# A change to a kernel

A Trainium2 kernel in raw Bass. Each change is traced through the code before it is run; then its result is given, and at the end why.

## The inputs

From the reference program:

~~~python
kernel_name = 'mk_macaron_d1_jaxref_r8_d97eaf'
_drawn_inputs = setup_inputs
def setup_inputs(seed: int=0):
    np.random.seed(seed)
    _w = jnp.asarray
    def _L0_attn_setup():
        import jax, jax.numpy as jnp
        import numpy as np
        HIDDEN = 128
        TILE = 128
        key = jax.random.key(seed)
        ks = jax.random.split(key, 9)
        B, S, D = (2, 512, HIDDEN)
        s = 1.0 / np.sqrt(D)
        return {'batch': jax.random.normal(ks[0], (B, S, D), jnp.float32), 'Wq': jax.random.normal(ks[1], (D, D), jnp.float32) * s, 'bq': jax.random.normal(ks[2], (D,), jnp.float32) * 0.01, 'Wk': jax.random.normal(ks[3], (D, D), jnp.float32) * s, 'bk': jax.random.normal(ks[4], (D,), jnp.float32) * 0.01, 'Wv': jax.random.normal(ks[5], (D, D), jnp.float32) * s, 'bv': jax.random.normal(ks[6], (D,), jnp.float32) * 0.01, 'Wo': jax.random.normal(ks[7], (D, D), jnp.float32) * s, 'bo': jax.random.normal(ks[8], (D,), jnp.float32) * 0.01}
    _L0_attn_in = _L0_attn_setup()
    def _L0_ffn_setup():
        import jax, jax.numpy as jnp
        import numpy as np
        TOP_K = 2
        E = 8
        D = 128
        F = 256
        B, S = (2, 128)
        key = jax.random.key(seed)
        ks = jax.random.split(key, 8)
        sc = 0.02
        return {'x_bsD': jax.random.normal(ks[0], (B, S, D), dtype=jnp.float32), 'router_DE': jax.random.normal(ks[1], (D, E), dtype=jnp.float32) * sc, 'w_in_shared_FD': jax.random.normal(ks[2], (F, D), dtype=jnp.float32) * sc, 'w_out_shared_DF': jax.random.normal(ks[3], (D, F), dtype=jnp.float32) * sc, 'w_swiglu_FD': jax.random.normal(ks[4], (F, D), dtype=jnp.float32) * sc, 'w_in_eDF': jax.random.normal(ks[5], (E, D, F), dtype=jnp.float32) * sc, 'w_swiglu_eDF': jax.random.normal(ks[6], (E, D, F), dtype=jnp.float32) * sc, 'w_out_eFD': jax.random.normal(ks[7], (E, F, D), dtype=jnp.float32) * sc}
    _L0_ffn_in = _L0_ffn_setup()
    _d = {'L0_attn_batch': _L0_attn_in['batch'], 'L0_attn_Wq': _L0_attn_in['Wq'], 'L0_attn_bq': _L0_attn_in['bq'], 'L0_attn_Wk': _L0_attn_in['Wk'], 'L0_attn_bk': _L0_attn_in['bk'], 'L0_attn_Wv': _L0_attn_in['Wv'], 'L0_attn_bv': _L0_attn_in['bv'], 'L0_attn_Wo': _L0_attn_in['Wo'], 'L0_attn_bo': _L0_attn_in['bo'], 'L0_ffn_router_DE': _L0_ffn_in['router_DE'], 'L0_ffn_w_in_shared_FD': _L0_ffn_in['w_in_shared_FD'], 'L0_ffn_w_out_shared_DF': _L0_ffn_in['w_out_shared_DF'], 'L0_ffn_w_swiglu_FD': _L0_ffn_in['w_swiglu_FD'], 'L0_ffn_w_in_eDF': _L0_ffn_in['w_in_eDF'], 'L0_ffn_w_swiglu_eDF': _L0_ffn_in['w_swiglu_eDF'], 'L0_ffn_w_out_eFD': _L0_ffn_in['w_out_eFD']}
    _x0 = _d['L0_attn_batch']
    _d['L0_attn_batch'] = jax.random.normal(jax.random.fold_in(jax.random.key(seed), 1), (16, 512, 128), dtype=_x0.dtype)
    del _x0
    return _d
def setup_inputs(seed=0):
    import zlib
    import numpy as np
    out = dict(_drawn_inputs(seed))
    spreads = {}
    factors = {'L0_attn_bq': 8.0,
     'L0_attn_bk': 8.0,
     'L0_attn_bv': 5.242,
     'L0_attn_bo': 5.433,
     'L0_ffn_router_DE': 8.0,
     'L0_ffn_w_in_shared_FD': 6.836,
     'L0_ffn_w_out_shared_DF': 6.76,
     'L0_ffn_w_swiglu_FD': 6.826,
     'L0_ffn_w_in_eDF': 8.0,
     'L0_ffn_w_swiglu_eDF': 8.0,
     'L0_ffn_w_out_eFD': 8.0}
    for name, (base, spread) in spreads.items():
        noise = np.random.default_rng([zlib.crc32(name.encode()), seed]).standard_normal(out[name].shape)
        drawn = base * np.exp(spread * noise) if base else spread * noise
        out[name] = jnp.asarray(drawn.astype(out[name].dtype))
    for name, factor in factors.items():
        out[name] = (out[name] * factor).astype(out[name].dtype)
    return out
~~~

## The kernel

This version passes the check below. Parts that the changes do not touch are left out, as marked.

~~~python
from contextlib import ExitStack
import concourse.bass as bass
from concourse import mybir
F32 = mybir.dt.float32
F32R = mybir.dt.float32r
BF16 = mybir.dt.bfloat16
I32 = mybir.dt.int32
U32 = mybir.dt.uint32
ACT = mybir.ActivationFunctionType
ALU = mybir.AluOpType
AXX = mybir.AxisListType.X
P = 128
BT = 4
TOPK = 2
# ... lines 15 to 32 left out
        self.before = self.base + self.n
# ... lines 34 to 37 left out
class At:
    def __init__(self, i, buf, uses, total):
        self.i, self.buf, self.uses = i, buf, uses
        self.live = not isinstance(i, int) or 0 <= i < total
# ... lines 42 to 57 left out
def due(count):
    return not isinstance(count, int) or count > 0
def macaron(nc, batch, wq, bq, wk, bk, wv, bv, wo, bo, router, w_in_sh, w_out_sh, w_sw_sh,
            w_in_e, w_sw_e, w_out_e, out):
    B, S, D = batch.shape
# ... lines 63 to 65 left out
    NB = T // BT
# ... lines 67 to 69 left out
    assert D == P and S == W and FC == 2 and E == 8
    CAP = N + P
    SLOTS = 8
    NT = -(-(TOPK * T + E - 1) // SLOTS) * SLOTS
    DUMMY = 8
    assert NT - TOPK * T <= DUMMY
    ROW = D + 1
    PADS = TOPK * N
    SCALE = float(D) ** -0.5
# ... lines 79 to 81 left out
    results = nc.dram_tensor("results", [PADS + (E + DUMMY) * P, D], F32).ap()
    results_t = results[0:PADS, :].rearrange("(k t p) d -> p k t d", k=TOPK, p=P)
    with ExitStack() as ctx:
# ... lines 85 to 91 left out
        X = sb("X", [P, T, D])
# ... lines 93 to 97 left out
        WOE = sb("WOE", [P, E * FC * D])
        SHH = sb("SHH", [P, 2 * F], F32R)
        SHL = sb("SHL", [P, 2 * F], F32R)
        WOS = sb("WOS", [P, FC, D])
        WT4 = sb("WT4", [P, 4, D])
# ... lines 103 to 105 left out
        bias_row = sb("bias_row", [1, 2, D])
        one_row = sb("one_row", [1, P])
        ident = sb("ident", [P, P])
        before = sb("before", [P, P], BF16)
# ... lines 110 to 112 left out
        dest = sb("dest", [P, TOPK, T], I32)
# ... lines 114 to 127 left out
        XN = sb("XN", [P, 2, BT, D])
# ... lines 129 to 136 left out
        TNH = sb("TNH", [P, 2, BT, TOPK])
        GATE = sb("GATE", [P, 2, BT, TOPK])
        HOT = sb("HOT", [P, BT, TOPK, E])
        HOTB = sb("HOTB", [P, BT, E], BF16)
        RANK = sb("RANK", [P, BT, E])
        PICK = sb("PICK", [P, BT, TOPK, E])
        POS = sb("POS", [P, 2, BT, TOPK], U32)
        PAY = sb("PAY", [P, 2, TOPK, BT, ROW])
# ... lines 145 to 155 left out
        YO = view(SLOTS * ROW, SLOTS, D)
        SSG = view(0, FC, W)
        SHH_T = view(FC * W, 2, FC * W)
        AN = view(0, BT, D)
# ... lines 160 to 170 left out
        Y2 = sb("Y2", [P, 2, TOPK, BT, D])
        big = sb("big", [P, 2, BT, W])
        V = sb("V", [P, 2, G, D])
# ... lines 174 to 179 left out
        vec = sem("vector_steps")
        act_s = sem("scalar_steps")
        pool_s = sem("pool_steps")
        k = dict((n, sem(n)) for n in (
            "weights_loaded small_loaded prep_transposed prep_read consts table_done pads_written "
            "normed xt_turned xt_copied xt_split scored topped tanh_done picked ranked "
            "rank_read gate_done pay0 pay1 placed up0 up1 silu0 silu1 hid0 hid1 down shared_added "
# ... lines 187 to 192 left out
        scattered = sems("scattered", 2)
# ... lines 194 to 198 left out
        def pool_carry(pool, which, n):
            if due(n):
# ... lines 201 to 213 left out
        wst = view(0, 6, D)
# ... lines 215 to 219 left out
        with nc.Block() as block:
# ... lines 221 to 234 left out
            def _(act):
# ... lines 236 to 240 left out
                for n, w in enumerate((wq, wk, wv, wo)):
                    act.dma_start(XN[:, 0, n, :], w).then_inc(small, 16)
# ... lines 243 to 250 left out
            def _(pool):
# ... lines 252 to 263 left out
                pool.tensor_copy(pad_rows[:, :, D:D + 1].bitcast(I32), ints[:, 0:E].unsqueeze(2)).then_inc(k["consts"], 1)
                st.did(pool.iota(dest[:, :, :], pattern=[[N, TOPK], [P, T]], base=0, channel_multiplier=1))
# ... lines 266 to 280 left out
                st.did(pool.tensor_copy(pad_rows[:, :, D:D + 1].bitcast(I32), ints[:, 0:E].unsqueeze(2)))
                st.settle()
            @block.tensor
            def _(pe):
# ... lines 285 to 288 left out
                for n in range(4):
                    pe.transpose(chunk(bank[1], n), XN[:, 0, n, :], ident[:, :])
# ... lines 291 to 306 left out
        def dve_table(dve, st, ffn):
# ... lines 308 to 318 left out
            st.did(dve.tensor_tensor(tee[:, :, :], upto[:, :, :], tiles.unsqueeze(1).to_broadcast([1, E, E]), ALU.mult))
# ... lines 320 to 323 left out
            st.did(dve.tensor_tensor(tbl, tile_no[:, :].unsqueeze(2).to_broadcast([1, NT, E]),
                                     ends.unsqueeze(1).to_broadcast([1, NT, E]), ALU.is_ge))
# ... lines 326 to 329 left out
            st.did(dve.tensor_tensor(tbl, tbl, tiles.unsqueeze(1).to_broadcast([1, NT, E]), ALU.mult))
            st.settle()
            st.did(dve.tensor_reduce(gone, tbl, AXX, ALU.add))
            st.did(dve.tensor_scalar(expert_of[:, :], ex, float(E - 1), None, ALU.min))
            st.settle()
            st.did(dve.tensor_tensor(row, tile_no[:, :], gone, ALU.subtract))
            st.did(dve.tensor_scalar(ex, ex, float(CAP), None, ALU.mult))
            st.settle()
            st.did(dve.scalar_tensor_tensor(out=row_of[:, :], in0=row, scalar=float(P), in1=ex,
                                            op0=ALU.mult, op1=ALU.add))
            st.signals(dve.tensor_copy(next_row[:, :], region[:, :]), k["table_done"], ffn + 1)
            st.settle()
        def xt_bank(done):
            return bank[3 if done else 0]
        def score_bank(done):
            return bank[1 if done else 7]
        def pe_route(pe, b, done):
            n = done + b.i
            pe.wait_ge(k["normed"], n + 1)
            for j in range(BT):
                mm = pe.transpose(chunk(xt_bank(done), j), XN[:, b.buf, j, :], ident[:, :])
            mm.then_inc(k["xt_turned"], 1)
        def pe_score(pe, b, done):
            n = done + b.i
            pe.wait_ge(k["xt_copied"], n + 1)
            if done and due(n):
                pe.wait_ge(k["rank_read"], n)
            for j in range(BT):
                mm = pe.matmul(score_bank(done)[:, j * E:(j + 1) * E], XT32[:, b.buf, j * P:(j + 1) * P], RT[:, :],
                               start=True, stop=True)
            mm.then_inc(k["scored"], 1)
        def pe_rank(pe, b, done):
            pe.wait_ge(k["picked"], done + b.i + 1)
            rk = bank[1][:, 0:BT * E]
            hot = HOTB[:, :, :].rearrange("p j e -> p (j e)")
            pe.matmul(rk, before[:, :], hot, start=True, stop=False)
            for s in range(1, BT):
                pe.matmul(rk[:, s * E:], ones[:, :], hot[:, 0:(BT - s) * E], start=False, stop=(s == BT - 1))
            tot = bank[1][:, BT * E:(BT + 1) * E]
            for j in range(BT):
                mm = pe.matmul(tot, ones[:, :], hot[:, j * E:(j + 1) * E], start=(j == 0), stop=(j == BT - 1))
            mm.then_inc(k["ranked"], 1)
        def act_copy_xt(act, b, done):
            n = done + b.i
            act.wait_ge(k["xt_turned"], n + 1)
            if done:
                act.wait_ge(k["xt_split"], n - 1)
            act.activation(XT32[:, b.buf, :], xt_bank(done)[:, :], ACT.Copy).then_inc(k["xt_copied"], 1)
        def act_gates(act, b, done):
            n = done + b.i
            act.wait_ge(k["topped"], n + 1)
            act.activation(TNH[:, b.buf, :, :], TOP[:, b.buf, :, 0:TOPK], ACT.Tanh, scale=0.5)\
               .then_inc(k["tanh_done"], 1)
        def act_payload(act, b, done):
            n = done + b.i
            act.wait_ge(k["gate_done"], n + 1)
            if due(BT * TOPK * 16 * (done // 2 + b.uses)):
                act.wait_ge(scattered[b.buf], BT * TOPK * 16 * (done // 2 + b.uses))
            for j in range(BT):
                ins = act.activation(PAY[:, b.buf, 1, j, 0:D], XN[:, b.buf, j, :], ACT.Copy,
                                     scale=GATE[:, b.buf, j, 1:2])
            ins.then_inc(k["pay1"], 1)
        def dve_moments(dve, st, b, which, sem_, count):
            dve.wait_ge(sem_, count)
            carry(dve, 1 + which)
            for j in range(BT):
                st.did(dve.bn_stats(ST[:, which, j, :], tile_of(X, BT * b.i + j).rearrange("p a d -> p (a d)")))
            return st.mark()
        def dve_mean_var(dve, st, b, which, after, name, done):
            dve.wait_ge(*after)
            carry(dve, 3 + which)
            for j in range(BT):
                ins = dve.bn_aggr(MV[:, which, j, :], ST[:, which, j, :])
            st.signals(ins, k[name], done + b.i + 1)
        def act_std(act, b, which, stats, name, done):
            act.wait_ge(k[stats], done + b.i + 1)
            act.activation(SD[:, which, :], MV[:, which, :, 1], ACT.Sqrt, bias=eps_c[:, :]).then_inc(k[name], 1)
        def dve_rstd(dve, st, b, which, name, done):
            dve.wait_ge(k[name], done + b.i + 1)
            st.did(dve.reciprocal(RST[:, which, :], SD[:, which, :]))
# ... lines 410 to 415 stand in the diff
                                        RST[:, 1, j:j + 1], ALU.subtract, ALU.mult)
            st.signals(ins, k["normed"], n + 1)
        def act_high(act, b):
            act.activation(XTH[:, b.buf, :], xt_bank(0)[:, :], ACT.Copy).then_inc(k["xt_high"], 1)
        def dve_low(dve, st, b):
            dve.wait_ge(k["xt_high"], b.i + 1)
            st.signals(dve.tensor_tensor(XTL[:, b.buf, :], XT32[:, b.buf, :], XTH[:, b.buf, :].bitcast(F32),
                                         ALU.subtract), k["xt_split"], b.i + 1)
        def act_high_kept(act, b):
            act.activation(XTH[:, b.buf, :], cut(XTR, W * b.i, W), ACT.Copy).then_inc(k["xt_high"], 1)
        def dve_low_kept(dve, st, b):
            dve.wait_ge(k["xt_high"], NB + b.i + 1)
            st.signals(dve.tensor_tensor(XTL[:, b.buf, :], cut(XTR, W * b.i, W), XTH[:, b.buf, :].bitcast(F32),
                                         ALU.subtract), k["kept_split"], b.i + 1)
        def dve_top(dve, st, b, done):
            n = done + b.i
            dve.wait_ge(k["scored"], n + 1)
            st.did(dve.tensor_copy(SC[:, :, :].rearrange("p j e -> p (j e)"), score_bank(done)[:, 0:BT * E]))
            st.settle()
            carry(dve)
            for j in range(BT):
                ins = dve.max(TOP[:, b.buf, j, :], SC[:, j, :])
            st.signals(ins, k["topped"], n + 1)
            st.settle()
            carry(dve)
            for j in range(BT):
                st.did(dve.max_index(TOPI[:, j, :], TOP[:, b.buf, j, :], SC[:, j, :]))
            st.settle()
            st.did(dve.tensor_tensor(HOT[:, :, :, :],
                                     TOPI[:, :, 0:TOPK].unsqueeze(3).to_broadcast([P, BT, TOPK, E]),
                                     expert_no[:, :].unsqueeze(1).unsqueeze(1).to_broadcast([P, BT, TOPK, E]),
                                     ALU.is_equal))
            st.settle()
            st.signals(dve.tensor_tensor(HOTB[:, :, :], HOT[:, :, 0, :], HOT[:, :, 1, :], ALU.add), k["picked"], n + 1)
        def dve_payload(dve, st, b, done):
            n = done + b.i
            dve.wait_ge(k["tanh_done"], n + 1)
            if due(BT * TOPK * 16 * (done // 2 + b.uses)):
                dve.wait_ge(scattered[b.buf], BT * TOPK * 16 * (done // 2 + b.uses))
            st.signals(dve.tensor_scalar(GATE[:, b.buf, :, :], TNH[:, b.buf, :, :], 0.5, 0.5, ALU.mult, ALU.add), k["gate_done"], n + 1)
            where = dest[:, :, BT * b.i:BT * b.i + BT] if isinstance(b.i, int) else dest[:, :, ds(BT * b.i, BT)]
            st.did(dve.tensor_copy(PAY[:, b.buf, :, :, D:D + 1].bitcast(I32), where.unsqueeze(3)))
            st.settle()
            for j in range(BT):
                ins = dve.tensor_scalar(PAY[:, b.buf, 0, j, 0:D], XN[:, b.buf, j, :],
                                               GATE[:, b.buf, j, 0:1], None, ALU.mult)
            st.signals(ins, k["pay0"], n + 1)
        def dve_place(dve, st, b, done):
            dve.wait_ge(k["ranked"], done + b.i + 1)
            st.did(dve.tensor_tensor(RANK[:, :, :], bank[1][:, 0:BT * E].rearrange("p (j e) -> p j e", e=E),
                                     next_row[:, :].unsqueeze(1).to_broadcast([P, BT, E]), ALU.add))
            st.settle()
            st.signals(dve.tensor_tensor(next_row[:, :], bank[1][:, BT * E:(BT + 1) * E], next_row[:, :], ALU.add), k["rank_read"], done + b.i + 1)
            st.did(dve.tensor_tensor(PICK[:, :, :, :], HOT[:, :, :, :],
                                     RANK[:, :, :].unsqueeze(2).to_broadcast([P, BT, TOPK, E]), ALU.mult))
            st.settle()
            with nc.allow_low_precision(reason="row numbers: whole, below 2^24"):
                st.signals(dve.tensor_reduce(POS[:, b.buf, :, :], PICK[:, :, :, :], AXX, ALU.add), k["placed"], done + b.i + 1)
        def pool_scatter(pool, b, done):
            n = done + b.i
            pool.wait_ge(k["pay0"], n + 1)
            pool.wait_ge(k["pay1"], n + 1)
            pool.wait_ge(k["placed"], n + 1)
            pool_carry(pool, "carried_s", n)
            for j in range(BT):
                for c in range(TOPK):
                    pool.indirect_dma_start(pairs, bass.IndirectOffsetOnAxis(ap=POS[:, b.buf, j, c:c + 1], axis=0),
                                            PAY[:, b.buf, c, j, :], None).then_inc(scattered[b.buf], 16)
        def pe_shared_up(pe, b, done):
            n = done + b.i
            pe.wait_ge(k["xt_split" if done == 0 else "kept_split"], b.i + 1)
            hi, lo = XTH[:, b.buf, :], XTL[:, b.buf, :]
            for c in range(FC):
                if due(n):
                    pe.wait_ge(k[f"hid{c}"], n)
                for g in range(2):
                    ps = bank[2 + 2 * c + g]
                    w = slice(g * F + c * P, g * F + (c + 1) * P)
                    pe.matmul(ps[:, :], SHL[:, w], hi, start=True, stop=False)
                    pe.matmul(ps[:, :], SHH[:, w], lo, start=False, stop=False)
# ... lines 496 to 502 left out
        def dve_shared_mul(dve, st, b, done):
            n = done + b.i
            for c in range(FC):
                dve.wait_ge(k[f"silu{c}"], n + 1)
                st.signals(dve.tensor_tensor(SHH_T[:, b.buf, c * W:(c + 1) * W], bank[3 + 2 * c][:, :], SSG[:, c, :], ALU.mult), k[f"hid{c}"], n + 1)
        def pe_shared_down(pe, b, done):
            n = done + b.i
            pe.wait_ge(k["hid1"], n + 1)
            if (done or isinstance(n, int)) and due(n):
# ... lines 512 to 517 left out
        def dve_shared_add(dve, st, b, done):
            dve.wait_ge(k["down"], done + b.i + 1)
            st.signals(dve.scalar_tensor_tensor(out=x_block(b), in0=bank[6][:, :].rearrange("p (j d) -> p j d", d=D),
                                            scalar=0.5, in1=x_block(b), op0=ALU.mult, op1=ALU.add), k["shared_added"], done + b.i + 1)
        with nc.Block() as block:
# ... lines 523 to 530 left out
            def _(dve):
                st = Steps(dve, vec, vec_at[0])
                def body(at):
# ... lines 534 to 544 left out
                    if ahead.live:
                        seen = dve_moments(dve, st, ahead, 1, x_loaded[ahead.buf], 16 * (ahead.uses + 1))
# ... lines 547 to 564 left out
            def _(act):
                def body(at):
# ... lines 567 to 573 left out
                    if b.live:
                        act_payload(act, b, 0)
# ... lines 576 to 595 left out
            def _(pool):
                rolled(pool, NB, 0, 0, lambda at: pool_scatter(pool, at(0), 0))
                for s in scattered:
                    pool.wait_ge(s, BT * TOPK * 16 * NB // 2)
        def experts(done):
            first = done == 0
            ffn = 0 if first else 1
            with nc.Block() as block:
                @block.vector
                def _(dve):
                    st = Steps(dve, vec, vec_at[0])
                    def body(at):
                        nx, t, od = at(2), at(0), at(-2)
                        if t.live:
                            dve.wait_ge(k["e_silu"], done + t.i + 1)
                            st.signals(dve.tensor_tensor(H[:, t.buf % 2, :], bank[2 + t.buf % 2][:, F:2 * F],
                                                     SG[:, t.buf % 2, :], ALU.mult), k["e_hid"], done + t.i + 1)
                        if od.live:
                            dve.wait_ge(k["e_down"], done + od.i + 1)
                            if due(16 * (done // SLOTS + od.uses)):
                                dve.wait_ge(y_sent[od.buf], 16 * (done // SLOTS + od.uses))
                            st.signals(dve.tensor_scalar(YO[:, od.buf, :], bank[6 + od.buf % 2][:, 0:D], 0.5, None,
                                                     ALU.mult), k["e_out"], done + od.i + 1)
# ... lines 619 to 625 left out
                def _(pool):
                    def send(at):
# ... lines 628 to 630 left out
                        pool.indirect_dma_start(
                            results, bass.IndirectOffsetOnAxis(ap=XS[:, t.buf, D:D + 1].bitcast(U32), axis=0),
# ... lines 633 to 637 left out
                def _(sp):
# ... lines 639 to 646 left out
                    def load(r):
                        sp.reg_load(rows, row_of[0:1, ds(r * SLOTS, SLOTS)])
                        for u in range(SLOTS):
                            row = sp.snap(rows[u], min_val=0, max_val=E * CAP + (DUMMY - 1) * P)
                            if due((r + done // SLOTS) * 16):
# ... lines 652 to 674 left out
                def _(pe):
# ... lines 676 to 679 left out
                    def body(nx, t, ld, od, up_reg, down_reg, wanted=None):
# ... lines 681 to 693 left out
                        if od.live:
# ... lines 695 to 697 left out
                            for c in range(FC):
                                mm = pe.matmul(bank[6 + od.buf % 2][:, 0:D], HT[:, od.buf % 2, c * P:(c + 1) * P],
                                               WOE[:, ds(e * FC * D + c * D, D)], start=(c == 0), stop=(c == FC - 1))
# ... lines 701 to 707 left out
                        if nx.live:
                            pe.wait_ge(xs_loaded[nx.buf], 16 * (done // SLOTS + nx.uses + 1))
                            pe.transpose(bank[nx.buf % 2][:, 0:P], XS[:, nx.buf, 0:D], ident[:, :])\
# ... lines 711 to 734 left out
        def load_y(sp, b, done):
            if due(done + b.i - 1):
                sp.wait_ge(k["combined"], done + b.i - 1)
            src = results_t[:, :, BT * b.i:BT * b.i + BT, :] if isinstance(b.i, int) else results_t[:, :, ds(BT * b.i, BT), :]
            for c in range(TOPK):
                sp.dma_start(Y2[:, b.buf, c, :, :], src[:, c, :, :]).then_inc(y_loaded[b.buf], 8 * 2)
        def pool_sum(pool, b, done):
            pool.wait_ge(y_loaded[b.buf], 32 * (done // 2 + b.uses + 1))
# ... lines 743 to 751 left out
        with nc.Block() as block:
# ... lines 753 to 756 left out
            def _(dve):
# ... lines 758 to 763 left out
                def normalise(new):
                    for j in range(BT):
                        ins = dve.tensor_scalar(AN[:, j:j + 1, :], tile_of(X, BT * new.i + j),
                                                MV[:, 0, j, 0:1], RST[:, 0, j:j + 1],
                                                ALU.subtract, ALU.mult)
                    st.signals(ins, k["a_normed"], new.i + 1)
                def update(c):
                    dve.wait_ge(k["proj_made"], c.i + 1)
                    st.signals(dve.tensor_tensor(x_block(c), bank[3][:, :].rearrange("p (j d) -> p j d", d=D),
                                                 x_block(c), ALU.add), k["updated"], c.i + 1)
                    return st.mark()
                def weight(b, n, after):
# ... lines 776 to 779 left out
                    elif n == 1:
                        ins = dve.tensor_tensor(R2[:, :, :], R1[:, :, :], sm, ALU.mult)
# ... lines 782 to 787 left out
                    else:
                        ins = dve.tensor_tensor(R2[:, :, :], R1[:, :, :], R4[:, :, :].to_broadcast([P, BT, G]),
                                                ALU.mult)
                    st.did(ins)
                    return st.mark()
                def scale(b, a):
                    e3 = big[:, b.buf, a, :].rearrange("p (g c) -> p g c", c=P)
                    st.signals(dve.tensor_tensor(e3, e3, R2[:, a, :].unsqueeze(2).to_broadcast([P, G, P]),
                                                 ALU.mult), k["scaled"], BT * b.i + (a + 1))
# ... lines 797 to 822 left out
                        dve_payload(dve, st, out, NB)
                        dve_place(dve, st, out, NB)
                    if ahead.live:
                        added = dve_add_results(dve, st, ahead, 0)
                    if b.live:
                        r1 = weight(b, 0, (k["probs_ready"], BT * (b.i + 1)))
                    if upd.live:
                        seen_u = dve_moments(dve, st, upd, 1, *updated)
                    if b.live:
                        r2 = weight(b, 1, r1)
                    if ahead.live:
                        seen = dve_moments(dve, st, ahead, 0, *added)
                    if b.live:
                        r3 = weight(b, 2, r2)
                    if upd.live:
                        dve_mean_var(dve, st, upd, 1, seen_u, "r_stats", NB)
                    if b.live:
                        r3 = weight(b, 3, r3)
                    if ahead.live:
                        dve_mean_var(dve, st, ahead, 0, seen, "a_stats", 0)
                    if b.live:
                        r4 = weight(b, 4, r3)
                        weight(b, 5, r4)
                    if old.live:
                        dve_top(dve, st, old, NB)
                rolled(dve, NB, 2, 4, body, st, 2 * 25)
                dve_table(dve, st, 1)
                vec_at[0] = st.base + st.n
            @block.scalar
            def _(act):
                def exps(b, a):
                    act.wait_ge(k["m_ready"], BT * b.i + (a + 1))
                    for g in range(G):
                        ins = act.activation(big[:, b.buf, a, g * P:(g + 1) * P], chunk(bank[4 + a % 2], g),
                                             ACT.Exp, bias=NM[:, b.buf, a, g:g + 1],
                                             accum_out=SUM[:, b.buf, a, g:g + 1])
                    ins.then_inc(k["probs_ready"], 1)
                def copy_turned(c, g):
                    h = g // 2
                    if g % 2 == 0:
                        act.wait_ge(k["t_even"], 2 * c.i + (h + 1))
                        act.activation(PT[:, 0, :], bank[6][:, :], ACT.Copy).then_inc(k["c_even"], 1)
                    else:
                        act.wait_ge(k["t_odd"], 2 * c.i + (h + 1))
                        act.activation(PT[:, 1, :], bank[7][:, :], ACT.Copy).then_inc(k["c_odd"], 1)
                def body(at):
                    new, b, c, old, out = at(1), at(0), at(-1), at(-3), at(-4)
                    if new.live:
                        act_std(act, new, 0, "a_stats", "a_std", 0)
                    if old.live:
                        act_std(act, old, 1, "r_stats", "r_std", NB)
                    if out.live:
                        act_gates(act, out, NB)
                    if b.live:
                        exps(b, 0)
                        exps(b, 1)
                        act.wait_ge(k["v_made"], b.i + 1)
                        act.activation(V[:, b.buf, :, :].rearrange("p g d -> p (g d)"), bank[0][:, :], ACT.Copy)\
                           .then_inc(k["v_ready"], 1)
                        exps(b, 2)
                    if c.live:
                        copy_turned(c, 0)
                        copy_turned(c, 1)
                    if b.live:
                        exps(b, 3)
                    if c.live:
                        copy_turned(c, 2)
                    if new.live:
                        act.wait_ge(k["a_turned"], new.i + 1)
                        act.activation(AXT, bank[0][:, :], ACT.Copy).then_inc(k["a_copied"], 1)
                    if c.live:
                        copy_turned(c, 3)
                    if new.live:
                        act.wait_ge(k["q_made"], new.i + 1)
                        act.activation(QT, bank[4][:, :], ACT.Identity, bias=bq_s[:, :], scale=SCALE)\
                           .then_inc(k["q_ready"], 1)
                        act.wait_ge(k["k_made"], new.i + 1)
                        act.activation(KT, bank[5][:, :], ACT.Identity, bias=bk_s[:, :]).then_inc(k["k_ready"], 1)
                    if old.live:
                        act_copy_xt(act, old, NB)
# ... lines 903 to 910 stand in the diff
                def score(b, a):
                    if a == 0:
                        pe.wait_ge(k["k_ready"], b.i + 1)
                    if a >= 2:
                        pe.wait_ge(k["probs_ready"], BT * b.i + (a - 1))
                    pe.matmul(bank[4 + a % 2][:, :], QT[:, a * P:(a + 1) * P], KT,
                              start=True, stop=True).then_inc(k["s_made"], 1)
                def turn(c, g):
                    name = ("even", "odd")[g % 2]
                    if g == 0:
                        pe.wait_ge(k["scaled"], BT * (c.i + 1))
                    for a in range(BT):
                        mm = pe.transpose(chunk(bank[6 + g % 2], a), big[:, c.buf, a, g * P:(g + 1) * P],
                                          ident[:, :])
                    mm.then_inc(k["t_" + name], 1)
                def times_values(c, g):
                    name = ("even", "odd")[g % 2]
                    pe.wait_ge(k["c_" + name], 2 * c.i + (g // 2 + 1))
                    pe.matmul(bank[2][:, :], V[:, c.buf, g, :], PT[:, g % 2, :], start=(g == 0),
                              stop=(g == G - 1)).then_inc(k["av_made"], 1)
                def body(at):
                    new, b, c, old, out = at(1), at(0), at(-1), at(-3), at(-4)
                    if b.live:
                        score(b, 2)
                    if c.live:
                        turn(c, 0)
                        turn(c, 1)
                    if b.live:
                        score(b, 3)
                    if new.live:
                        pe.wait_ge(k["a_normed"], new.i + 1)
                        if due(new.i):
                            pe.wait_ge(k["v_ready"], new.i)
                        for j in range(BT):
                            mm = pe.transpose(chunk(bank[0], j), AN[:, j, :], ident[:, :])
                        mm.then_inc(k["a_turned"], 1)
                    if out.live:
                        pe_rank(pe, out, NB)
                    if c.live:
                        times_values(c, 0)
                        turn(c, 2)
                        times_values(c, 1)
                        turn(c, 3)
                    if old.live:
                        pe_route(pe, old, NB)
                    if new.live:
                        pe.wait_ge(k["a_copied"], new.i + 1)
                        if due(BT * new.i - 1):
                            pe.wait_ge(k["probs_ready"], BT * new.i - 1)
                        pe.matmul(bank[4][:, :], WT4[:, 0, :], AXT, start=True, stop=True)\
                          .then_inc(k["q_made"], 1)
                        if due(BT * new.i):
                            pe.wait_ge(k["probs_ready"], BT * new.i)
                        pe.matmul(bank[5][:, :], WT4[:, 1, :], AXT, start=True, stop=True)\
                          .then_inc(k["k_made"], 1)
                    if c.live:
                        times_values(c, 2)
                    if c.live:
                        times_values(c, 3)
                    if old.live:
                        pe_score(pe, old, NB)
                    if new.live:
                        score(new, 0)
                        score(new, 1)
                        for j in range(BT):
                            pe.matmul(chunk(bank[0], j), AXT[:, j * P:(j + 1) * P], WT4[:, 2, :],
                                      start=True, stop=False)
                            mm = pe.matmul(chunk(bank[0], j), one_row[:, :], bias_row[:, 0, :], start=False, stop=True)
                        mm.then_inc(k["v_made"], 1)
                    if c.live:
                        pe.wait_ge(k["ot_ready"], c.i + 1)
                        for j in range(BT):
                            pe.matmul(chunk(bank[3], j), OT[:, j * P:(j + 1) * P], WT4[:, 3, :], start=True, stop=False)
                            mm = pe.matmul(chunk(bank[3], j), one_row[:, :], bias_row[:, 1, :], start=False, stop=True)
                        mm.then_inc(k["proj_made"], 1)
                rolled(pe, NB, 1, 4, body)
            @block.gpsimd
            def _(pool):
                def body(at):
                    ahead, old, out = at(2), at(-3), at(-4)
# ... lines 991 to 996 stand in the diff
                        pool.tensor_copy(cut(XTR, W * old.i, W), XT32[:, old.buf, :]).then_inc(k["xt_split"], 1)
                rolled(pool, NB, 2, 4, body)
                for s in scattered:
                    pool.wait_ge(s, BT * TOPK * 16 * NB)
        experts(NT)
        with nc.Block() as block:
            @block.sync
            def _(sp):
                def body(at):
                    b, old = at(0), at(-2)
                    if b.live:
                        load_y(sp, b, NB)
                    if old.live:
                        sp.wait_ge(k["combined"], NB + old.i + 1)
                        if due(16 * old.uses):
                            sp.wait_ge(stored[old.buf], 16 * old.uses)
                        sp.dma_start(out_t[:, BT * old.i:BT * old.i + BT, :] if isinstance(old.i, int)
                                     else out_t[:, ds(BT * old.i, BT), :], x_block(old)).then_inc(stored[old.buf], 16)
                rolled(sp, NB, 0, 2, body)
                for s in stored:
                    sp.wait_ge(s, 16 * NB // 2)
            @block.gpsimd
            def _(pool):
                rolled(pool, NB, 0, 0, lambda at: pool_sum(pool, at(0), NB))
            @block.tensor
            def _(pe):
                def body(at):
                    new, b = at(1), at(0)
                    if new.live:
                        pe_shared_up(pe, new, NB)
                    if b.live:
                        pe_shared_down(pe, b, NB)
                rolled(pe, NB, 1, 0, body)
            @block.scalar
            def _(act):
                def body(at):
                    nxt, new = at(2), at(1)
                    if nxt.live:
                        act_high_kept(act, nxt)
                    if new.live:
                        act_shared(act, new, NB)
                rolled(act, NB, 2, 0, body)
            @block.vector
            def _(dve):
                st = Steps(dve, vec, vec_at[0])
                def body(at):
                    nxt, new, b = at(2), at(1), at(0)
                    if new.live:
                        dve_shared_mul(dve, st, new, NB)
                    if nxt.live:
                        dve_low_kept(dve, st, nxt)
                    if b.live:
                        dve_shared_add(dve, st, b, NB)
                        dve.wait_ge(k["shared_added"], NB + b.i + 1)
                        dve_add_results(dve, st, b, NB)
                rolled(dve, NB, 2, 0, body, st, 0)
_INS = ["L0_attn_batch", "L0_attn_Wq", "L0_attn_bq", "L0_attn_Wk", "L0_attn_bk", "L0_attn_Wv", "L0_attn_bv",
        "L0_attn_Wo", "L0_attn_bo", "L0_ffn_router_DE", "L0_ffn_w_in_shared_FD", "L0_ffn_w_out_shared_DF",
        "L0_ffn_w_swiglu_FD", "L0_ffn_w_in_eDF", "L0_ffn_w_swiglu_eDF", "L0_ffn_w_out_eFD"]
def kernel(**inputs):
    import numpy as np
    import concourse.bacc as bacc
    from concourse.bass_utils import run_bass_kernel_spmd as run
    nc = bacc.Bacc("TRN2", target_bir_lowering=False, num_devices=1)
    arrays, args = {}, []
    for name in _INS:
        a = np.ascontiguousarray(inputs[name])
        arrays[name] = a
        args.append(nc.dram_tensor(name, a.shape, mybir.dt.from_np(a.dtype), kind="ExternalInput").ap())
    shape = arrays["L0_attn_batch"].shape
    args.append(nc.dram_tensor("out", shape, F32, kind="ExternalOutput").ap())
    macaron(nc, *args)
    r = run(nc, [arrays], core_ids=[0])
    return r.results[0]["out"]
~~~

## The check

Each version is built for the chip and then run in the instruction-level simulator with its race detector on. The run must end, and the outputs must be finite and agree with the reference within bounds. A version can fail by a data race, a semaphore race, a deadlock, NaN or inf, wrong values, a read of memory that it has not written, or a refusal by the build. The simulator fills memory that was never written with NaN and refuses most reads of bytes that still belong to an earlier tile.

## Change 1, to the kernel above

~~~diff
--- before.py
+++ after.py
@@ -410,6 +410,8 @@
             return st.mark()
         def dve_norm(dve, st, b, done):
             n = done + b.i
+            if done:
+                dve.wait_ge(k["pay1"], n - 1)
             for j in range(BT):
                 t = BT * b.i + j
                 ins = dve.tensor_scalar(XN[:, b.buf, j:j + 1, :], tile_of(X, t), MV[:, 1, j, 0:1],
@@ -903,8 +905,6 @@
                     if c.live:
                         act.wait_ge(k["av_made"], 4 * (c.i + 1))
                         act.activation(OT, bank[2][:, :], ACT.Copy).then_inc(k["ot_ready"], 1)
-                    if out.live:
-                        act_payload(act, out, NB)
                 rolled(act, NB, 1, 4, body)
             @block.tensor
             def _(pe):
@@ -991,6 +991,12 @@
                     if ahead.live:
                         pool_sum(pool, ahead, 0)
                     if out.live:
+                        pool.wait_ge(k["gate_done"], NB + out.i + 1)
+                        if due(BT * TOPK * 16 * (NB // 2 + out.uses)):
+                            pool.wait_ge(scattered[out.buf], BT * TOPK * 16 * (NB // 2 + out.uses))
+                        pool.tensor_tensor(PAY[:, out.buf, 1, :, 0:D], XN[:, out.buf, :, :],
+                                           GATE[:, out.buf, :, 1:2].to_broadcast([P, BT, D]), ALU.mult)\
+                            .then_inc(k["pay1"], 1)
                         pool_scatter(pool, out, NB)
                     if old.live:
                         pool.wait_ge(k["xt_copied"], NB + old.i + 1)
~~~

### Trace

1. Hunks in order.
 - `dve_norm`: when `done` is nonzero, the Vector engine waits for `pay1 >= n - 1` before writing `XN[:, b.buf]`.
 - Scalar body: `act_payload(act, out, NB)` goes, and with it the waits on `gate_done` and `scattered[buf]`.
 - Pool body: it gains those two waits and one `tensor_tensor` writing `PAY[:, out.buf, 1, :, 0:D]` from `XN` and `GATE`, incrementing `pay1`, ahead of `pool_scatter`.

2. Sizes. The batch is 16 x 512 tokens, so T = 64 and NB = 16. `XN` is [P,2,4,128], so its slice is [P,4,128]. `PAY` is [P,2,2,4,129], and its slice is [P,4,128] with row step 129. `GATE[:, buf, :, 1:2]` is [P,4,1], broadcast to [P,4,128], as `R4` is broadcast over its last dimension. All are SBUF operands used for an fp32 multiply. The Trainium skill's GPSIMD page bars this engine from PSUM, and none of these operands is there. Legal.

3. Is the value right? The scalar form computed XN times `GATE[..., j, 1:2]` per j; the new one takes the same column for all four j. The slot is c = 1. Same values.

4. Does Pool see `XN` of block n complete? Pool runs `out = at(-4)` one trip after `old = at(-3)` for the same block. In that earlier trip it waited `xt_copied >= NB + i + 1`; Scalar signals this after `xt_turned`, which PE signals after `normed >= n + 1`. `gate_done` then covers `GATE`. Both reads are ordered.

5. Who may overwrite `XN` too early? Previously `act_std(n)` stood behind `act_payload(n-2)` on Scalar, and Vector waited for the std. That chain has gone. Payload n-2 is the (n-1)th `pay1` increment, counting from zero. Values: n = 16 waits 15, n = 17 waits 16, both met by the first phase's 16 increments; n = 18 waits 17, the payload of block 16; n = 31 waits 30, the payload of 29. The count is exact.

6. Can `GATE` be overwritten while Pool reads it? Vector's payload n+2 waits on `scattered[buf]` before its `GATE` write. For block 18, done//2 + uses = 8 + 1 = 9, giving 4*2*16*9 = 1152. Reaching it needs block 16's eight scatters, each issued after `pay1 >= 17`. Closed.

7. PAY hazards. Pool waits on the same `scattered` total, so previous scatters have finished reading. Vector's concurrent writes to `PAY` are column D and c = 0, while Pool writes columns 0:D of c = 1. The row step of 129 makes Pool's span straddle column D without touching it. Byte sets are disjoint. The following scatter waits `pay1 >= n + 1`, a completion signal, as well as `pay0` and `placed`; this also answers the skill's warning that consecutive Pool instructions do not synchronise the cores.

8. Does the new Vector wait close a cycle? At trip t, norm handles t-3 and needs Pool's payload of t-5, from Pool trip t-1. That needs `gate_done` for t-5, issued by Vector in trip t-1. Before it, Pool trip t-2 needs `xt_copied` for t-5, reaching back to the norm of t-5 in Vector trip t-2. `pool_sum` for t+1 also precedes it; its middle lines are left out, but y loads depend on `combined >= t`, reached by earlier sums. At t = 5 the payload of local block 0 comes from Pool trip 4 and Vector trip 4. The last norm, t = 18, needs the payload from Pool trip 17. Every printed edge goes backwards.

9. Does Pool's own new waiting stall `xt_split`? The copy already stood after `pool_scatter`, which waits `pay0`. Vector makes `pay0` after both `gate_done` and its own `scattered` wait. Nothing later than before is required.

10. What else leaned on Scalar's removed waits? `act_gates` rewrites `TNH` after `topped` for n, which follows Vector's payload n-2. `act_copy_xt` keeps its `xt_split` wait and its `xt_turned` wait, with PE's score n-2 earlier in PE order. `exps` waits `m_ready`, and `OT` keeps the `av_made` chain. Each retains its own order.

11. Is `pay1` ambiguous with two incrementing engines? First-phase increments come from Scalar, and `pool_scatter` consumes through `pay1 >= 16` before that block ends. Later increments are Pool's alone, 17 to 32. They do not compete.

12. Weighing: the riskiest access is the Pool read of `XN` against `dve_norm` two blocks later, closed by `dve.wait_ge(k["pay1"], n - 1)`. Left-out `pool_sum` and loop lines leave modest doubt. The forecast is a pass.

Verdict before the run: it passes the check (chance of passing: 90 in 100).

### Result

The version passed the check.

## Why change 1 passed

A near version failed with a data race:

~~~text
RaceCondition: Single-core race (core 0)
WRITE(XN) without proper synchronization with prior op READ(XN) which is Pool instruction #453, but this WRITE is only synchronized with Pool instructions through #452.
Prior Instruction I-5832 :  PL TensorTensor wait:S[scattered0]>=1024 out=[dt.float32@PAY_set+516:[[2064, 128], [129, 4], [1, 128]]] in=[dt.float32@XN_set:[[1024, 128], [1, 512]], dt.float32@GATE_set+1:[[16, 128], [2, 4], [0, 128]]] op=AluOpType.mult  update:S[pay1]++1
[cut]
~~~

From that version to this one:

~~~diff
--- before.py
+++ after.py
@@ -411,4 +411,6 @@
         def dve_norm(dve, st, b, done):
             n = done + b.i
+            if done:
+                dve.wait_ge(k["pay1"], n - 1)
             for j in range(BT):
                 t = BT * b.i + j
~~~

The weak place is reuse of `XN`, which has two buffers. Pool now reads `XN[:, out.buf, :, :]` for block n-2, and `dve_norm` later overwrites the same buffer for block n. In the old kernel Scalar did that read in `act_payload`. Vector's wait on the next `act_std` came behind it on the same queue, so the read was ordered before the rewrite. Moving the multiply to Pool removes that link.

The line that replaces it is `dve.wait_ge(k["pay1"], n - 1)`. Blocks count from zero, so the (n-1)th `pay1` increment is the one made by payload n-2. For n = 18 it waits for 17, the increment of block 16.

The near version lacks only this wait. Its message names the Pool `TensorTensor` as the reader of `XN`: instruction #453, with `S[scattered0]>=1024` and `S[pay1]++1`. The write was synchronized only through #452. The value 1024 is 128 * 8, which fits block 16 in buffer 0. The message does not print the writer; it is likely `dve_norm` of block 18.

The rule, from the message, is that a write must be ordered after the earlier read on another engine. The wait adds no cycle: payload n-2 is issued a trip before norm n, and the run ended.

The trace in hindsight. The forecast was right. Step 5 decided it: it found the lost `act_std` behind `act_payload` order and counted the new wait for n = 16, 17, 18 and 31. Step 8 rested partly on left-out lines: the middle of `pool_sum`, and the place of `dve_norm` in the Vector body. The result settles that doubt for the simulator, since the run ended without deadlock. A run on the chip is not run.

To carry over. When a read of a double-buffered tile moves to another engine, find which queue order used to hold back the next writer, and check that an order such as a wait on the new reader's completion, on a later compute instruction of its engine, or on work issued after a wait for it (as `scattered` for `GATE` in step 6), holds it back now, with the exact count for two blocks earlier.
